# A change to a kernel

A Trainium2 kernel in Tile. Each change is traced through the code before it is run; then its result is given, and at the end why.

## The inputs

From the reference program:

~~~python
kernel_name = 'mk_seq_preln_d1_jaxref_r4_3aadac'
_drawn_inputs = setup_inputs
def setup_inputs(seed: int=0):
    np.random.seed(seed)
    _w = jnp.asarray
    def _L0_attn_setup():
        import jax, jax.numpy as jnp
        import numpy as np
        B, S, D = (4, 256, 512)
        H, G = (16, 2)
        HD = D // H
        def rotate_half(x):
            x1, x2 = (x[..., :x.shape[-1] // 2], x[..., x.shape[-1] // 2:])
            return jnp.concatenate([-x2, x1], axis=-1)
        key = jax.random.key(seed)
        ks = jax.random.split(key, 9)
        scale = 0.02
        return {'x': jax.random.normal(ks[0], (B, S, D), jnp.float32), 'wq': jax.random.normal(ks[1], (D, D), jnp.float32) * scale, 'bq': jnp.zeros((D,), jnp.float32), 'wk': jax.random.normal(ks[2], (D, G * HD), jnp.float32) * scale, 'bk': jnp.zeros((G * HD,), jnp.float32), 'wv': jax.random.normal(ks[3], (D, G * HD), jnp.float32) * scale, 'bv': jnp.zeros((G * HD,), jnp.float32), 'wo': jax.random.normal(ks[4], (D, D), jnp.float32) * scale, 'bo': jnp.zeros((D,), jnp.float32)}
    _L0_attn_in = _L0_attn_setup()
    def _L0_ffn_setup():
        import jax, jax.numpy as jnp
        import numpy as np
        E4M3_MAX = 448.0
        def _quant_e4m3(t):
            amax = jnp.max(jnp.abs(t)).astype(jnp.float32)
            scale = jnp.maximum(amax / E4M3_MAX, 1e-12)
            fp8 = (t.astype(jnp.float32) / scale).astype(jnp.float8_e4m3fn)
            return (fp8, scale)
        def _scaled_mm(a_fp8, b_fp8, sa, sb):
            acc = jnp.matmul(a_fp8.astype(jnp.float32), b_fp8.astype(jnp.float32))
            return (acc * (sa * sb)).astype(jnp.bfloat16)
        key = jax.random.key(seed)
        k1, k2 = jax.random.split(key)
        x = jax.random.normal(k1, (4, 512, 512), dtype=jnp.bfloat16)
        weight = (jax.random.normal(k2, (512, 512), dtype=jnp.bfloat16) * 0.02).astype(jnp.bfloat16)
        return {'x': x, 'weight': weight}
    _L0_ffn_in = _L0_ffn_setup()
    _d = {'L0_attn_x': _L0_attn_in['x'], 'L0_attn_wq': _L0_attn_in['wq'], 'L0_attn_bq': _L0_attn_in['bq'], 'L0_attn_wk': _L0_attn_in['wk'], 'L0_attn_bk': _L0_attn_in['bk'], 'L0_attn_wv': _L0_attn_in['wv'], 'L0_attn_bv': _L0_attn_in['bv'], 'L0_attn_wo': _L0_attn_in['wo'], 'L0_attn_bo': _L0_attn_in['bo'], 'L0_ffn_weight': _L0_ffn_in['weight']}
    _x0 = _d['L0_attn_x']
    _d['L0_attn_x'] = jax.random.normal(jax.random.fold_in(jax.random.key(seed), 1), (2, 2048, 512), dtype=_x0.dtype)
    del _x0
    return _d
def setup_inputs(seed=0):
    import zlib
    import numpy as np
    out = dict(_drawn_inputs(seed))
    spreads = {'L0_attn_bq': (0.0, 0.8),
     'L0_attn_bk': (0.0, 0.8),
     'L0_attn_bv': (0.0, 0.1),
     'L0_attn_bo': (0.0, 0.1)}
    factors = {'L0_attn_wq': 8.0, 'L0_attn_wk': 8.0, 'L0_attn_wv': 8.0}
    for name, (base, spread) in spreads.items():
        noise = np.random.default_rng([zlib.crc32(name.encode()), seed]).standard_normal(out[name].shape)
        drawn = base * np.exp(spread * noise) if base else spread * noise
        out[name] = jnp.asarray(drawn.astype(out[name].dtype))
    for name, factor in factors.items():
        out[name] = (out[name] * factor).astype(out[name].dtype)
    return out
~~~

## The kernel

This version passes the check below. Lines that stand in the diff are not repeated here, as marked.

~~~python
from contextlib import ExitStack
import concourse.bass as bass
import concourse.tile as tile
from concourse import bass_isa, mybir
from concourse._compat import with_exitstack
from concourse.masks import make_identity
F32 = mybir.dt.float32
F32R = mybir.dt.float32r
BF16 = mybir.dt.bfloat16
U32 = mybir.dt.uint32
AF = mybir.ActivationFunctionType
ALU = mybir.AluOpType
AX = mybir.AxisListType
P = 128
HEADS = 16
GROUPS = 2
HD = 32
TB = 512
NT = TB // P
EPS = 1e-5
E4M3_MAX = 448.0
@with_exitstack
def preln_attn_fp8_ffn_kernel(
    ctx: ExitStack,
    tc: tile.TileContext,
    x: bass.AP,
    wq: bass.AP,
    bq: bass.AP,
    wk: bass.AP,
    bk: bass.AP,
    wv: bass.AP,
    bv: bass.AP,
    wo: bass.AP,
    bo: bass.AP,
    w_ffn: bass.AP,
    cos_t: bass.AP,
    sin_t: bass.AP,
    rot_t: bass.AP,
    out: bass.AP,
):
    nc = tc.nc
    B, S, D = x.shape
    NB = S // TB
    NTS = S // P
    NKB = S // TB
    DC = D // P
    NBLK = B * NB
# ... lines 48 to 71 stand in the diff
        t = xpool.tile([P, NT, D], F32, tag="x", name=f"x_{name}_{n}")
        nc.sync.dma_start(t, x_in[n])
        return t
    x0 = load_x(0, "kv")
    wk_sb = const.tile([P, DC, KD], F32, tag="wk", name="wk_sb")
    nc.scalar.dma_start(wk_sb, wk.rearrange("(c p) n -> p c n", p=P))
    wv_sb = const.tile([P, DC, KD], F32, tag="wv", name="wv_sb")
    nc.scalar.dma_start(wv_sb, wv.rearrange("(c p) n -> p c n", p=P))
    rot_sb = const.tile([P, P], F32, tag="rot", name="rot_sb")
    nc.scalar.dma_start(rot_sb, rot_t)
    wq_sb = const.tile([P, DC, D], F32, tag="wq", name="wq_sb")
    nc.scalar.dma_start(wq_sb, wq.rearrange("(c p) n -> p c n", p=P))
    bq_sb = const.tile([P, DC], F32, tag="bq", name="bq_sb")
    bk_sb = const.tile([KD, 1], F32, tag="bk", name="bk_sb")
    with nc.allow_non_contiguous_dma(reason="biases onto partitions"):
        nc.scalar.dma_start(bq_sb, bq.rearrange("(c p) -> p c", p=P))
        nc.scalar.dma_start(bk_sb, bk.rearrange("(p o) -> p o", o=1))
    bv_sb = const.tile([P, KD], F32, tag="bv", name="bv_sb")
    nc.scalar.dma_start(bv_sb, bv.partition_broadcast(P))
    wo_sb = const.tile([P, DC, D], F32, tag="wo", name="wo_sb")
    nc.scalar.dma_start(wo_sb, wo.rearrange("(c p) n -> p c n", p=P))
    bo_sb = const.tile([P, D], F32, tag="bo", name="bo_sb")
    nc.scalar.dma_start(bo_sb, bo.partition_broadcast(P))
    ident = const.tile([P, P], F32, tag="ident", name="ident")
    make_identity(nc, ident)
    ident_bf = const.tile([P, P], BF16, tag="ident_bf", name="ident_bf")
    nc.vector.tensor_copy(ident_bf, ident)
    neg_half = const.tile([P, NT], F32, tag="neg_half", name="neg_half")
    nc.gpsimd.memset(neg_half, -0.5)
    ones = const.tile([P, HD], F32, tag="ones", name="ones")
    nc.gpsimd.memset(ones, 1.0)
    sel = const.tile([P, 4, P], F32R, tag="sel", name="sel")
# ... lines 104 to 121 stand in the diff
        nc.gpsimd.tensor_tensor(rstd, var, neg_half, ALU.pow)
    def quantized_scale(amax, scale, inv):
        whole = small.tile([P, 1], F32, tag="whole", name="whole")
        nc.gpsimd.partition_all_reduce(whole, amax, P, bass_isa.ReduceOp.max)
        nc.vector.tensor_scalar(scale, whole, 1.0 / E4M3_MAX, 1e-12, ALU.mult, ALU.max)
        nc.vector.reciprocal(inv, scale)
    def round_e4m3(dst, v, magic):
        nc.vector.tensor_scalar(
            magic.bitcast(U32), v.bitcast(U32), 0x7F800000, None, ALU.bitwise_and
        )
        nc.vector.tensor_scalar(magic, magic, 2.0**-6, 1.5 * 2.0**20, ALU.max, ALU.mult)
        nc.gpsimd.tensor_tensor(v, v, magic, ALU.add)
        nc.vector.tensor_tensor(dst, v, magic, ALU.subtract)
# ... lines 135 to 141 stand in the diff
    rstd1 = const.tile([P, NBLK, NT], F32, tag="rstd1", name="rstd1")
    def load_tables(n):
        blk = n % NB
        csb = cs.tile([P, 2, TB], F32, tag="cs", name=f"cs_{n}")
        nc.sync.dma_start(csb[:, 0, :], cos_t[:, blk * TB : (blk + 1) * TB])
# ... lines 147 to 153 stand in the diff
                xt[:, i, :],
                mean1[:, n, i : i + 1],
                rstd1[:, n, i : i + 1],
# ... lines 157 to 170 stand in the diff
        yield
        r = bank(f"r_{name}")
        nc.tensor.matmul(r[:rows], rot_sb[:rows, :rows], q[:rows], start=True, stop=True)
        u = t2(f"u_{name}")
        nc.vector.tensor_tensor(u[:rows], r[:rows], csb[:rows, 1, :], ALU.mult)
        nc.gpsimd.tensor_tensor(q[:rows], q[:rows], csb[:rows, 0, :], ALU.mult)
# ... lines 177 to 183 stand in the diff
        kS[0, g] = key_tile("kS", 0, g)
        dkS[0, g] = key_tile("dkS", 0, g)
        for b in range(1, B):
            for what, far in (("kS", kS_far), ("dkS", dkS_far)):
                far[b, g] = dram.tile(
                    [P, S], F32, tag=f"{what}_far_{b}_{g}", name=f"{what}_far_{b}_{g}"
                )
    def fetch_keys(what, b, g):
        near, far = (kS, kS_far) if what == "kS" else (dkS, dkS_far)
        near[b, g] = key_tile(what, b, g)
        nc.sync.dma_start(near[b, g].bitcast(F32), far[b, g])
    def project_kv(n, xt=None):
        b, blk = divmod(n, NB)
        if xt is None:
            xt = load_x(n, "kv")
            yield
            yield
        csb = load_tables(n)
        yield from layernorm_stats(xt, mean1[:, n, :], rstd1[:, n, :], f"1_{n}")
        yield
        xnT = wide.tile([P, DC, TB], F32, tag="xnT", name=f"xnT_kv_{n}")
        yield from normalized(n, xt, xnT, f"kv_{n}")
# ... lines 206 to 224 stand in the diff
                nc.tensor.matmul(
                    pv[:, :KD],
                    xnT[:, c, i * P : (i + 1) * P],
                    wv_sb[:, c, :],
                    start=(c == 0),
                    stop=(c == DC - 1),
                )
            nc.vector.tensor_tensor(
                vX[b][:, blk * NT + i, :, :],
                pv[:, :KD].rearrange("p (g d) -> p g d", g=GROUPS),
# ... lines 235 to 249 stand in the diff
                    part = (lo if r >= 2 else hi)[g * HD : (g + 1) * HD, :].bitcast(F32)
                    rows = slice(r * HD, (r + 1) * HD)
                    if b == 0:
                        nc.sync.dma_start(near[b, g][rows, cols].bitcast(F32), part)
                    else:
# ... lines 255 to 332 stand in the diff
    amax2 = const.tile([P, NBLK * NT], F32, tag="amax2", name="amax2")
    y_far = [
        dram.tile([P, NT, D], F32, tag=f"y_far_{n}", name=f"y_far_{n}") for n in range(NBLK)
# ... lines 336 to 357 stand in the diff
        yield from layernorm_stats(xt, mean2[:, n, :], rstd2[:, n, :], f"2_{n}")
        yield
        for i in range(NT):
            t = t2(f"xn2_{n}_{i}")
            nc.vector.tensor_scalar(
                t,
                xt[:, i, :],
                mean2[:, n, i : i + 1],
                rstd2[:, n, i : i + 1],
                ALU.subtract,
                ALU.mult,
            )
            nc.vector.tensor_reduce(
                amax2[:, n * NT + i : n * NT + i + 1], t, AX.X, ALU.max, apply_absolute_value=True
            )
            yield
# ... lines 374 to 390 stand in the diff
        quantized_scale(wmax1, w_scale, inv)
        yield
        for o in range(DC):
            v = t2(f"w_scaled_{o}")
            nc.vector.tensor_scalar(v, w[o], inv, None, ALU.mult)
            magic = t2(f"w_magic_{o}")
# ... lines 397 to 403 stand in the diff
            yield
# ... lines 405 to 440 stand in the diff
                next(queue[0])
# ... lines 442 to 570 stand in the diff
    x_inv = small.tile([P, 1], F32, tag="x_inv", name="x_inv")
    quantized_scale(xmax, x_scale, x_inv)
    y_scale = small.tile([P, 1], F32, tag="y_scale", name="y_scale")
    nc.vector.tensor_tensor(y_scale, x_scale, w_scale, ALU.mult)
    for n in range(NBLK):
        yt = wide.tile([P, NT, D], F32, tag="attn", name=f"y_{n}", bufs=2)
        nc.sync.dma_start(yt, y_far[n])
        for half in range(NT // 2):
            v = ppool.tile([P, 2, D], F32, tag="p", name=f"v8_{n}_{half}")
            magic = ppool.tile([P, 2, D], F32, tag="p", name=f"magic_{n}_{half}")
            xq = ppool.tile([P, 2, D], BF16, tag="p", name=f"xq_{n}_{half}")
            for h in range(2):
                i = 2 * half + h
                nc.vector.tensor_scalar(
                    v[:, h, :],
                    yt[:, i, :],
                    mean2[:, n, i : i + 1],
                    rstd2[:, n, i : i + 1],
                    ALU.subtract,
                    ALU.mult,
                )
            nc.vector.tensor_scalar(v, v, x_inv, None, ALU.mult)
            round_e4m3(xq, v, magic)
            for h in range(2):
                i = 2 * half + h
                tp = ps_s.tile([P, DC, P], BF16, tag="s", name=f"xtp_{n}_{i}")
                for c in range(DC):
# ... lines 598 to 604 stand in the diff
                    )
                y = w2.tile([P, D], BF16, tag="w2", name=f"y_{n}_{i}")
                nc.scalar.activation(y, py, AF.Copy, scale=y_scale)
                nc.gpsimd.tensor_tensor(yt[:, i, :], yt[:, i, :], y, ALU.add)
        nc.sync.dma_start(y_out[n], yt)
_INS = [
    "L0_attn_x",
    "L0_attn_wq",
    "L0_attn_bq",
    "L0_attn_wk",
    "L0_attn_bk",
    "L0_attn_wv",
    "L0_attn_bv",
    "L0_attn_wo",
    "L0_attn_bo",
    "L0_ffn_weight",
]
_OUTS = [((2, 2048, 512), "float32")]
def _tables(seq):
    import numpy as np
    exponent = np.arange(0, HD, 2, dtype=np.float32) / np.float32(HD)
    inv_freq = np.float32(1.0) / np.power(np.float64(2500), exponent).astype(np.float32)
    freqs = np.outer(inv_freq, np.arange(seq, dtype=np.float32)).astype(np.float32)
    freqs = np.tile(freqs, (P // (HD // 2), 1))
    rot = np.zeros((P, P), np.float32)
    for m in range(P):
        lower = m % HD < HD // 2
        rot[m + HD // 2 if lower else m - HD // 2, m] = -1.0 if lower else 1.0
    return {"cos": np.cos(freqs), "sin": np.sin(freqs), "rot": rot}
def kernel(**inputs):
    import numpy as _np
    import concourse.bacc as _bacc
    import concourse.tile as _tile
    from concourse import mybir as _mybir
    from concourse.bass_utils import run_bass_kernel_spmd as _run
    nc = _bacc.Bacc("TRN2", target_bir_lowering=False, num_devices=1)
    arrays, args = {}, []
    given = {name: inputs[name] for name in _INS}
    given.update(_tables(inputs["L0_attn_x"].shape[1]))
    for name, a in given.items():
        a = _np.ascontiguousarray(a)
        arrays[f"in_{name}_dram"] = a
        args.append(nc.dram_tensor(f"in_{name}_dram", a.shape, _mybir.dt.from_np(a.dtype), kind="ExternalInput").ap())
    for i, (shape, dtype) in enumerate(_OUTS):
        dt = _mybir.dt.from_np(_np.dtype(dtype))
        args.append(nc.dram_tensor(f"out_{i}_dram", shape, dt, kind="ExternalOutput").ap())
    with _tile.TileContext(nc) as tc:
        preln_attn_fp8_ffn_kernel(tc, *args)
    r = _run(nc, [arrays], core_ids=[0])
    return r.results[0]["out_0_dram"]
~~~

## The check

Each version is built for the chip and then run in the instruction-level simulator with its race detector on. The run must end, and the outputs must be finite and agree with the reference within bounds. A version can fail by a data race, a semaphore race, a deadlock, NaN or inf, wrong values, a read of memory that it has not written, or a refusal by the build. The simulator fills memory that was never written with NaN and refuses most reads of bytes that still belong to an earlier tile. Tile gives a tile its slot at its first write; tiles of one tag take their slots in the order in which the code first writes them, while other ready work may be reordered; a deadlock over slots is found when the kernel is built.

## Change 1, to the kernel above

~~~diff
--- before.py
+++ after.py
@@ -48,24 +48,41 @@
     QUADS = HEADS // 4
     KD = GROUPS * HD
     SCALE = 1.0 / HD
+    HB = 256
+    HT = HB // P
+    HALVES = TB // HB
+    ROUND = 4
+    ROUNDS = NTS // ROUND
+    LEAD = 3
     const = ctx.enter_context(tc.tile_pool(name="const", bufs=1))
     xpool = ctx.enter_context(tc.tile_pool(name="x", bufs=2))
     keys = ctx.enter_context(tc.tile_pool(name="keys", bufs=1))
     wide = ctx.enter_context(tc.tile_pool(name="wide", bufs=1))
-    ppool = ctx.enter_context(tc.tile_pool(name="p", bufs=6))
-    papool = ctx.enter_context(tc.tile_pool(name="pa", bufs=2))
+    ppool = ctx.enter_context(tc.tile_pool(name="p", bufs=8))
+    papool = ctx.enter_context(tc.tile_pool(name="pa", bufs=3))
     w2 = ctx.enter_context(tc.tile_pool(name="w2", bufs=6))
     cs = ctx.enter_context(tc.tile_pool(name="cs", bufs=1))
     small = ctx.enter_context(tc.tile_pool(name="small", bufs=4))
     dram = ctx.enter_context(tc.tile_pool(name="dram", bufs=1, space=bass.MemoryType.DRAM))
+    ps_t = ctx.enter_context(tc.tile_pool(name="ps_t", bufs=1, space=bass.MemoryType.PSUM))
     ps_s = ctx.enter_context(tc.tile_pool(name="ps_s", bufs=2, space=bass.MemoryType.PSUM))
-    ps_t = ctx.enter_context(tc.tile_pool(name="ps_t", bufs=2, space=bass.MemoryType.PSUM))
     ps_av = ctx.enter_context(tc.tile_pool(name="ps_av", bufs=1, space=bass.MemoryType.PSUM))
-    ps_sum = ctx.enter_context(tc.tile_pool(name="ps_sum", bufs=1, space=bass.MemoryType.PSUM))
+    ps_work = ctx.enter_context(tc.tile_pool(name="ps_work", bufs=1, space=bass.MemoryType.PSUM))
     def t2(name, dtype=F32):
         return w2.tile([P, TB], dtype, tag="w2", name=name)
-    def bank(name):
-        return ps_s.tile([P, TB], F32, tag="s", name=name)
+    spread = [0]
+    def bank(name, dtype=F32):
+        shape = [P, TB * 4 // mybir.dt.size(dtype)] if dtype != F32 else [P, TB]
+        if attending[0]:
+            return ps_work.tile(shape, dtype, tag="work", name=name)
+        spread[0] += 1
+        kind = spread[0] % 4
+        if kind < 2:
+            return ps_t.tile([P, TB], F32, tag="EO"[kind], name=name)
+        if kind == 2:
+            return ps_work.tile([P, TB], F32, tag="work", name=name)
+        return ps_av.tile([P, TB], F32, tag="av", name=name)
+    attending = [False]
     x_in = x.rearrange("b (n t p) d -> (b n) p t d", t=NT, p=P)
     y_out = out.rearrange("b (n t p) d -> (b n) p t d", t=NT, p=P)
     def load_x(n, name):
@@ -104,18 +121,16 @@
     nc.gpsimd.memset(sel.bitcast(F32), 0.0)
     for j in range(4):
         nc.gpsimd.memset(sel[j * HD : j * HD + 2, j, :].bitcast(F32), -1.0)
-    mrows = []
-    for k in range(2):
-        t = const.tile([P, TB], F32R, tag=f"mrow{k}", name=f"mrow{k}")
-        nc.gpsimd.memset(t.bitcast(F32), 0.0)
-        mrows.append(t)
+    mrow = const.tile([P, HB], F32R, tag="mrow", name="mrow")
+    nc.gpsimd.memset(mrow.bitcast(F32), 0.0)
     def layernorm_stats(src, mean, rstd, name):
         stats = small.tile([P, NT, 6], F32, tag="stats", name=f"stats_{name}")
         mv = small.tile([P, NT, 2], F32, tag="mv", name=f"mv_{name}")
         for i in range(NT):
             nc.vector.bn_stats(stats[:, i, :], src[:, i, :])
             nc.vector.bn_aggr(mv[:, i, :], stats[:, i, :])
-            yield
+            if i % 2:
+                yield
         var = small.tile([P, NT], F32, tag="var", name=f"var_{name}")
         nc.vector.tensor_scalar(var, mv[:, :, 1], EPS, None, ALU.add)
         nc.vector.tensor_copy(mean, mv[:, :, 0])
@@ -135,7 +150,7 @@
     def halves(src, rows, name):
         hi = t2(f"hi_{name}", F32R)
         lo = t2(f"lo_{name}", F32R)
-        nc.gpsimd.tensor_copy(hi[:rows], src)
+        nc.scalar.copy(hi[:rows], src)
         nc.gpsimd.tensor_tensor(lo[:rows], src, hi[:rows].bitcast(F32), ALU.subtract)
         return hi, lo
     mean1 = const.tile([P, NBLK, NT], F32, tag="mean1", name="mean1")
@@ -147,7 +162,7 @@
         nc.sync.dma_start(csb[:, 1, :], sin_t[:, blk * TB : (blk + 1) * TB])
         return csb
     def normalized(n, xt, xnT, name):
-        for i in range(NT):
+        def normalize(i):
             xn = t2(f"xn_{name}_{i}")
             nc.vector.tensor_scalar(
                 xn,
@@ -157,14 +172,24 @@
                 ALU.subtract,
                 ALU.mult,
             )
-            yield
+            return xn
+        xn = normalize(0)
+        yield
+        for i in range(NT):
+            ahead = normalize(i + 1) if i + 1 < NT else None
             tp = bank(f"tp_{name}_{i}")
             for c in range(DC):
                 nc.tensor.transpose(tp[:, c * P : (c + 1) * P], xn[:, c * P : (c + 1) * P], ident)
             nc.scalar.copy(
                 xnT[:, :, i * P : (i + 1) * P], tp.rearrange("p (c t) -> p c t", c=DC)
             )
-        yield
+            xn = ahead
+            yield
+    def product(dst, lhs, rhs):
+        for c in range(DC):
+            nc.tensor.matmul(dst, lhs(c), rhs(c), start=(c == 0), stop=(c == DC - 1))
+            if c < DC - 1:
+                yield
     def rope(dst, src, bias, rows, csb, name):
         q = t2(f"q_{name}")
         nc.scalar.activation(q[:rows], src[:rows], AF.Identity, bias=bias)
@@ -177,7 +202,7 @@
         nc.gpsimd.tensor_tensor(dst, u[:rows], q[:rows], ALU.add)
         yield
     kS, dkS, kS_far, dkS_far, vX = {}, {}, {}, {}, {}
-    k_before = {}
+    kx = const.tile([KD, HB + TB], F32, tag="kx", name="kx")
     def key_tile(what, b, g):
         return keys.tile([P, S], F32R, tag=f"{what}{g}", name=f"{what}_{b}_{g}")
     for g in range(GROUPS):
@@ -206,19 +231,12 @@
         if b not in vX:
             vX[b] = wide.tile([P, NTS, GROUPS, HD], F32, tag="vX", name=f"vX_{b}", bufs=2)
         pk = bank(f"pk_{n}")
-        for c in range(DC):
-            nc.tensor.matmul(
-                pk[:KD], wk_sb[:, c, :], xnT[:, c, :], start=(c == 0), stop=(c == DC - 1)
-            )
-        kx = wide.tile([KD, P + TB], F32, tag="kx", name=f"kx_{n}")
+        yield from product(pk[:KD], lambda c: wk_sb[:, c, :], lambda c: xnT[:, c, :])
         if blk == 0:
-            nc.gpsimd.memset(kx[:, :P], 0.0)
+            nc.gpsimd.memset(kx[:, :HB], 0.0)
         else:
-            nc.gpsimd.tensor_copy(kx[:, :P], k_before.pop(b))
-        yield from rope(kx[:, P:], pk, bk_sb, KD, csb, f"k_{n}")
-        if blk < NB - 1:
-            k_before[b] = small.tile([KD, P], F32, tag="k_before", name=f"k_before_{n}", bufs=1)
-            nc.gpsimd.tensor_copy(k_before[b], kx[:, TB:])
+            nc.gpsimd.tensor_copy(kx[:, :HB], kx[:, TB:])
+        yield from rope(kx[:, HB:], pk, bk_sb, KD, csb, f"k_{n}")
         for i in range(NT):
             pv = bank(f"pv_{n}_{i}")
             for c in range(DC):
@@ -235,15 +253,14 @@
                 bv_sb.rearrange("p (g d) -> p g d", g=GROUPS),
                 ALU.add,
             )
-            if i % 2:
-                yield
+            yield
         cols = slice(blk * TB, (blk + 1) * TB)
         for what, near, far in (("k", kS, kS_far), ("dk", dkS, dkS_far)):
             if what == "k":
-                src = kx[:, P:]
+                src = kx[:, HB:]
             else:
                 src = t2(f"dk_{n}")[:KD]
-                nc.gpsimd.tensor_tensor(src, kx[:, P:], kx[:, :TB], ALU.subtract)
+                nc.gpsimd.tensor_tensor(src, kx[:, HB:], kx[:, :TB], ALU.subtract)
             hi, lo = halves(src, KD, f"{what}_{n}")
             for g in range(GROUPS):
                 for r in range(4):
@@ -255,78 +272,74 @@
                         nc.sync.dma_start(far[b, g][rows, cols], part)
             yield
     q_raw = {}
-    def project_q(n, xt=None):
-        if xt is None:
-            xt = load_x(n, "q")
-            csb = load_tables(n)
-            yield
-            yield
-        else:
-            csb = load_tables(n)
+    def project_q(n):
+        xt = load_x(n, "q")
+        csb = load_tables(n)
+        yield
+        yield
         xnT = wide.tile([P, DC, TB], F32, tag="xnT", name=f"xnT_q_{n}")
         yield from normalized(n, xt, xnT, f"q_{n}")
         q = wide.tile([P, QUADS, TB], F32, tag="q", name=f"q_{n}", bufs=2)
         for m in range(QUADS):
             pq = bank(f"pq_{n}_{m}")
-            for c in range(DC):
-                nc.tensor.matmul(
-                    pq,
-                    wq_sb[:, c, m * P : (m + 1) * P],
-                    xnT[:, c, :],
-                    start=(c == 0),
-                    stop=(c == DC - 1),
-                )
-                if c == 1:
-                    yield
+            yield from product(
+                pq, lambda c, m=m: wq_sb[:, c, m * P : (m + 1) * P], lambda c: xnT[:, c, :]
+            )
             yield from rope(q[:, m, :], pq, bq_sb[:, m : m + 1], P, csb, f"q_{n}_{m}")
         q_raw[n] = q
-    units = [(n, quad) for n in range(NBLK) for quad in range(QUADS)]
+    quads = [(n, quad) for n in range(NBLK) for quad in range(QUADS)]
+    units = [(k, half) for k in range(len(quads)) for half in range(HALVES)]
     qst = {}
-    def stack_queries(u):
-        n, quad = units[u]
+    def stack_queries(k):
+        n, quad = quads[k]
         hi, lo = halves(q_raw[n][:, quad, :], P, f"q_{n}_{quad}")
-        qst[u] = []
+        qst[k] = []
         for j in range(4):
-            t = wide.tile([P, TB], F32R, tag=f"qst{j}", name=f"qst_{u}_{j}", bufs=3)
+            t = wide.tile([P, TB], F32R, tag=f"qst{j}", name=f"qst_{k}_{j}", bufs=2)
             for r in range(4):
                 part = (lo if r % 2 else hi)[j * HD : (j + 1) * HD, :].bitcast(F32)
                 nc.sync.dma_start(t[r * HD : (r + 1) * HD, :].bitcast(F32), part)
-            qst[u].append(t)
-    def group(u):
-        return units[u][1] // (QUADS // GROUPS)
-    parts = {}
-    def scores_for_maxima(u, order):
-        b = units[u][0] // NB
-        part = small.tile([P, NT, 4, NKB], F32, tag="part", name=f"part_{u}", bufs=2)
-        parts[u] = part
-        for i, kb, j in order:
-            s = bank(f"s_{u}_{i}_{kb}_{j}")
-            nc.tensor.matmul(
-                s,
-                qst[u][j][:, i * P : (i + 1) * P],
-                kS[b, group(u)][:, kb * TB : (kb + 1) * TB],
-                start=True,
-                stop=True,
-            )
-            nc.vector.tensor_reduce(part[:, i, j, kb : kb + 1], s, AX.X, ALU.max)
-            yield
+            qst[k].append(t)
+    def batch(k):
+        return quads[k][0] // NB
+    def group(k):
+        return quads[k][1] // (QUADS // GROUPS)
+    def scores_for_maxima():
+        for u, (k, half) in enumerate(units):
+            part = small.tile([P, HT, 4, NKB], F32, tag="part", name=f"part_{u}", bufs=3)
+            for i in range(HT):
+                for kb in range(NKB):
+                    for j in range(4):
+                        s = ps_s.tile([P, TB], F32, tag="s", name=f"s_{u}_{i}_{kb}_{j}")
+                        at = (half * HT + i) * P
+                        nc.tensor.matmul(
+                            s,
+                            qst[k][j][:, at : at + P],
+                            kS[batch(k), group(k)][:, kb * TB : (kb + 1) * TB],
+                            start=True,
+                            stop=True,
+                        )
+                        nc.vector.tensor_reduce(part[:, i, j, kb : kb + 1], s, AX.X, ALU.max)
+                        if j == 1:
+                            yield u
+                    if (i, kb) == (HT - 1, NKB - 1):
+                        mview = mrow.rearrange("p (i j r) -> p i j r", i=HT, j=4)
+                        mx = small.tile([P, HT, 4], F32, tag="mx", name=f"mx_{u}")
+                        nc.vector.tensor_reduce(mx, part, AX.X, ALU.max)
+                        nc.vector.tensor_copy(mview[:, :, :, 0], mx)
+                        nc.vector.tensor_tensor(
+                            mview[:, :, :, 1], mx, mview[:, :, :, 0].bitcast(F32), ALU.subtract
+                        )
+                    yield u
     maxima = {}
     def gather_maxima(u):
-        mrow = mrows[u % 2]
-        mview = mrow.rearrange("p (i j r) -> p i j r", i=NT, j=4)
-        mx = small.tile([P, NT, 4], F32, tag="mx", name=f"mx_{u}")
-        nc.vector.tensor_reduce(mx, parts.pop(u), AX.X, ALU.max)
-        nc.vector.tensor_copy(mview[:, :, :, 0], mx)
-        nc.vector.tensor_tensor(
-            mview[:, :, :, 1], mx, mview[:, :, :, 0].bitcast(F32), ALU.subtract
-        )
-        tp = bank(f"mtp_{u}")
-        for i in range(NT):
+        tp = ps_s.tile([P, TB], F32, tag="s", name=f"mtp_{u}")
+        for i in range(HT):
             nc.tensor.transpose(
                 tp[:, i * P : (i + 1) * P], mrow[:, i * P : (i + 1) * P].bitcast(F32), ident
             )
-        mT = wide.tile([P, TB], F32R, tag="mT", name=f"mT_{u}")
-        nc.scalar.copy(mT, tp)
+        mT = wide.tile([P, HB], F32R, tag="mT", name=f"mT_{u}")
+        nc.scalar.copy(mT, tp[:, :HB])
         maxima[u] = mT
     mean2 = const.tile([P, NBLK, NT], F32, tag="mean2", name="mean2")
     rstd2 = const.tile([P, NBLK, NT], F32, tag="rstd2", name="rstd2")
@@ -336,22 +349,14 @@
     ]
     def finish_block(n, attn):
         xt = load_x(n, "res")
-        for _ in range(9):
+        for _ in range(2):
             yield
         for i in range(NT):
             nc.gpsimd.tensor_tensor(xt[:, i, :], xt[:, i, :], bo_sb, ALU.add)
-        for i in range(NT):
             po = bank(f"po_{n}_{i}")
-            for c in range(DC):
-                nc.tensor.matmul(
-                    po,
-                    attn[:, c, i * P : (i + 1) * P],
-                    wo_sb[:, c, :],
-                    start=(c == 0),
-                    stop=(c == DC - 1),
-                )
-                if c == 1:
-                    yield
+            yield from product(
+                po, lambda c, i=i: attn[:, c, i * P : (i + 1) * P], lambda c: wo_sb[:, c, :]
+            )
             nc.vector.tensor_tensor(xt[:, i, :], po, xt[:, i, :], ALU.add)
             yield
         nc.sync.dma_start(y_far[n], xt)
@@ -374,17 +379,17 @@
     w_scale = const.tile([P, 1], F32, tag="w_scale", name="w_scale")
     wT = const.tile([P, DC, D], BF16, tag="wT", name="wT")
     def prepare_weight():
-        w = [w2.tile([P, D], BF16, tag="w2", name=f"w_ffn_{o}") for o in range(DC)]
+        w_all = xpool.tile([P, DC, D], BF16, tag="x", name="w_ffn")
+        w = [w_all[:, o, :] for o in range(DC)]
         wmax = small.tile([P, DC], F32, tag="wmax", name="wmax")
-        w_rows = w_ffn.rearrange("(c p) k -> c p k", p=P)
-        for o in range(DC):
-            nc.sync.dma_start(w[o], w_rows[o])
+        nc.sync.dma_start(w_all, w_ffn.rearrange("(c p) k -> p c k", p=P))
         yield
         yield
         for o in range(DC):
             nc.vector.tensor_reduce(
                 wmax[:, o : o + 1], w[o], AX.X, ALU.max, apply_absolute_value=True
             )
+            yield
         wmax1 = small.tile([P, 1], F32, tag="wmax1", name="wmax1")
         nc.vector.tensor_reduce(wmax1, wmax, AX.X, ALU.max)
         inv = const.tile([P, 1], F32, tag="winv", name="winv")
@@ -397,7 +402,7 @@
             round_e4m3(w[o], v, magic)
             yield
             yield
-            tp = ps_s.tile([P, DC, P], BF16, tag="s", name=f"wtp_{o}")
+            tp = ps_work.tile([P, DC, P], BF16, tag="work", name=f"wtp_{o}")
             for c in range(DC):
                 nc.tensor.transpose(tp[:, c, :], w[o][:, c * P : (c + 1) * P], ident_bf)
             nc.scalar.copy(wT[:, :, o * P : (o + 1) * P], tp)
@@ -405,36 +410,19 @@
     def run(steps):
         for _ in steps:
             pass
-    straight = [(i, kb, j) for kb in range(NKB) for i in range(NT) for j in range(4)]
-    by_rows = [(i, kb, j) for i in range(NT) for kb in range(NKB) for j in range(4)]
     run(project_kv(0, x0))
     run(project_q(0))
     stack_queries(0)
-    stack_queries(1)
-    first = scores_for_maxima(0, straight)
     for n in range(1, NB):
         run(project_kv(n))
-        for _ in range(NT * 4):
-            next(first)
-    run(first)
+    stack_queries(1)
+    scores = scores_for_maxima()
+    for _ in range(HT * NKB * 2):
+        next(scores)
     gather_maxima(0)
-    attns = {}
+    attending[0] = True
     queue = []
-    closing = []
     attn_of = {}
-    def enqueue(u):
-        n, quad = units[u]
-        blk = n % NB
-        if quad == 0 and n > 0:
-            queue.append(finish_block(n - 1, attn_of.pop(n - 1)))
-        if quad == 1 and n + 1 < NBLK:
-            queue.append(project_q(n + 1))
-        if n < NB and (u % 4 == 2 or u == 0) and u != NB * QUADS - 2:
-            later = NB + (0 if u == 0 else u // 4 + 1)
-            if later < NBLK:
-                queue.append(project_kv(later))
-        if u == NB * QUADS + 6:
-            queue.append(prepare_weight())
     def work():
         while queue:
             try:
@@ -442,129 +430,146 @@
                 return
             except StopIteration:
                 queue.pop(0)
-    def finish_heads(u, attn, av, sums):
-        n, quad = units[u]
-        nc.scalar.copy(attn[:, quad, :], av)
-        yield
-        yield
-        yield
-        inv = t2(f"inv_{u}")
-        nc.scalar.copy(inv, sums)
-        yield
-        for k in range(4):
-            piece = slice(k * P, (k + 1) * P)
-            nc.vector.reciprocal(inv[:, piece], inv[:, piece])
-            yield
-        nc.gpsimd.tensor_tensor(attn[:, quad, :], attn[:, quad, :], inv, ALU.mult)
-    behind = []
-    clock = 0
-    def values(u, kc, probs, av):
-        g = group(u)
-        b = units[u][0] // NB
-        for j in range(4):
-            nc.tensor.matmul(
-                av[j * HD : (j + 1) * HD, :],
-                vX[b][:, kc, g, :],
-                probs[j // 2][:, j % 2, :],
-                start=(kc == 0),
-                stop=(kc == NTS - 1),
-                tile_position=(0, j * HD),
-            )
-    def add_sums(kc, pair, sums):
-        for j in range(4):
-            nc.tensor.matmul(
-                sums[j * HD : (j + 1) * HD, :],
-                ones,
-                pair[j // 2][:, j % 2, :],
-                start=(kc == 1),
-                stop=(kc == NTS - 1),
-                tile_position=(0, j * HD),
-            )
+    def enqueue(u):
+        k, half = units[u]
+        n, quad = quads[k]
+        if half == 0 and quad == 0:
+            if n + 1 < NBLK:
+                queue.append(project_q(n + 1))
+            if NB + n < NBLK:
+                queue.append(project_kv(NB + n))
+            if n == NB:
+                queue.append(prepare_weight())
+        if half == 0:
+            if k + 1 < len(quads) and k + 1 not in qst:
+                while quads[k + 1][0] not in q_raw:
+                    work()
+                stack_queries(k + 1)
+            b = batch(k)
+            if b + 1 < B and n == (b + 1) * NB - 1:
+                if quad == 2:
+                    fetch_keys("kS", b + 1, 0)
+                    fetch_keys("dkS", b + 1, 0)
+            if b > 0 and n == b * NB and quad == 0:
+                fetch_keys("kS", b, 1)
+                fetch_keys("dkS", b, 1)
     finishing = []
-    for u, (n, quad) in enumerate(units):
-        b = n // NB
-        if quad == 0:
-            attn_of[n] = wide.tile([P, QUADS, TB], F32, tag="attn", name=f"attn_{n}", bufs=2)
-        enqueue(u)
-        if b + 1 < B:
-            left = (b + 1) * NB * QUADS - u
-            if left == 3:
-                fetch_keys("kS", b + 1, 0)
-            elif left == 2:
-                fetch_keys("dkS", b + 1, 0)
-            elif left == 1:
-                fetch_keys("kS", b + 1, 1)
-        if b > 0 and u == b * NB * QUADS:
-            fetch_keys("dkS", b, 1)
-        steps = scores_for_maxima(u + 1, by_rows) if u + 1 < len(units) else iter(())
-        g = group(u)
-        av = ps_av.tile([P, TB], F32, tag="av", name=f"av_{u}")
-        sums = ps_sum.tile([P, TB], F32, tag="sum", name=f"sums_{u}")
-        T = [ps_t.tile([P, 2, TB], F32, tag="t", name=f"T_{u}_{h}") for h in range(2)]
-        for j in range(4):
-            nc.tensor.matmul(
-                T[j // 2][:, j % 2, :], sel[:, j, :], maxima[u], start=True, stop=True
-            )
-        probs_before = None
-        for kc in range(NTS):
-            next(steps, None)
-            next(steps, None)
-            if kc in (0, 4, 8, 12):
-                next(steps, None)
-            probs = []
-            for h in range(2):
-                for j in range(2 * h, 2 * h + 2):
-                    nc.tensor.matmul(
-                        T[h][:, j % 2, :],
-                        dkS[b, g][:, kc * P : (kc + 1) * P],
-                        qst[u][j],
-                        start=False,
-                        stop=True,
-                        skip_group_check=True,
-                    )
-                p = ppool.tile([P, 2, TB], F32, tag="p", name=f"p_{u}_{kc}_{h}")
-                nc.scalar.activation(p, T[h], AF.Exp, scale=SCALE)
-                probs.append(p)
-            next(steps, None)
-            next(steps, None)
-            if kc == NTS - 1:
-                run(steps)
-                if u + 1 < len(units):
-                    gather_maxima(u + 1)
-            else:
-                if kc == 8 and u + 2 < len(units):
-                    while units[u + 2][0] not in q_raw:
+    def finish_heads(u, avs):
+        k, half = units[u]
+        n, quad = quads[k]
+        both = w2.tile([P, 2, HB], F32, tag="w2", name=f"both_{u}")
+        nc.scalar.copy(both, avs)
+        yield
+        for c in range(HB // P):
+            piece = both[:, 1, c * P : (c + 1) * P]
+            nc.vector.reciprocal(piece, piece)
+            yield
+        nc.gpsimd.tensor_tensor(
+            attn_of[n][:, quad, half * HB : (half + 1) * HB], both[:, 0, :], both[:, 1, :], ALU.mult
+        )
+        if quad == QUADS - 1 and half == HALVES - 1:
+            queue.append(finish_block(n, attn_of.pop(n)))
+    def step_finishing():
+        for f in list(finishing):
+            if next(f, "end") == "end":
+                finishing.remove(f)
+    def columns(u, chunks, probs, pairs, avs):
+        k, half = units[u]
+        for kc, p in zip(chunks, probs):
+            for j in range(4):
+                nc.tensor.matmul(
+                    avs[j * HD : (j + 1) * HD, 0, :],
+                    vX[batch(k)][:, kc, group(k), :],
+                    p[:, j, :],
+                    start=(kc == 0),
+                    stop=(kc == NTS - 1),
+                    tile_position=(0, j * HD),
+                    skip_group_check=True,
+                )
+        for i, pa in enumerate(pairs):
+            for j in range(4):
+                nc.tensor.matmul(
+                    avs[j * HD : (j + 1) * HD, 1, :],
+                    ones,
+                    pa[:, j, :],
+                    start=False,
+                    stop=(chunks[-1] == NTS - 1 and i == len(pairs) - 1),
+                    tile_position=(0, j * HD),
+                    skip_group_check=True,
+                )
+    def add_pair(u, kc, a, b):
+        pa = papool.tile([P, 4, HB], F32, tag="pa", name=f"pa_{u}_{kc}")
+        nc.gpsimd.tensor_tensor(pa, a, b, ALU.add)
+        return pa
+    def close_round(before):
+        u, r, chunks, probs, pairs = before
+        if r == 0:
+            avs_of[u] = ps_av.tile([P, 2, HB], F32, tag="av", name=f"avs_{u}")
+        columns(u, chunks, probs, pairs, avs_of[u])
+        if r == ROUNDS - 1:
+            f = finish_heads(u, avs_of.pop(u))
+            next(f)
+            finishing.append(f)
+    avs_of = {}
+    before = None
+    with tc.manual_schedule():
+        for _ in range(LEAD):
+            next(scores)
+        for u, (k, half) in enumerate(units):
+            n, quad = quads[k]
+            if half == 0 and quad == 0:
+                attn_of[n] = wide.tile(
+                    [P, QUADS, TB], F32, tag="attn", name=f"attn_{n}", bufs=2
+                )
+            enqueue(u)
+            banks = [
+                ps_t.tile([P, 4, HB], F32, tag="EO"[parity], name=f"T_{u}_{parity}")
+                for parity in range(2)
+            ]
+            for r in range(ROUNDS):
+                chunks = list(range(r * ROUND, (r + 1) * ROUND))
+                probs, pairs = [], []
+                for slot, kc in enumerate(chunks):
+                    T = banks[kc % 2]
+                    if kc < 2:
+                        for j in range(4):
+                            nc.tensor.matmul(
+                                T[:, j, :],
+                                sel[:, j, :],
+                                maxima[u],
+                                start=(j % 2 == 0),
+                                stop=True,
+                                skip_group_check=True,
+                            )
+                    for j in range(4):
+                        nc.tensor.matmul(
+                            T[:, j, :],
+                            dkS[batch(k), group(k)][:, kc * P : (kc + 1) * P],
+                            qst[k][j][:, half * HB : (half + 1) * HB],
+                            start=False,
+                            stop=True,
+                            skip_group_check=True,
+                        )
+                    p = ppool.tile([P, 4, HB], F32, tag="p", name=f"p_{u}_{kc}")
+                    nc.scalar.activation(p, T, AF.Exp, scale=SCALE)
+                    probs.append(p)
+                    next(scores, None)
+                    step_finishing()
+                    if slot == 1:
+                        pairs.append(add_pair(u, kc, *probs[:2]))
+                    if slot in (1, 2) or (slot == 3 and n < NB):
                         work()
-                    stack_queries(u + 2)
-                work()
-            for item in [f for f in behind if f[0] <= clock]:
-                item[1]()
-                behind.remove(item)
-            behind.append((clock + 1, lambda a=(u, kc, probs, av): values(*a)))
-            if kc % 2:
-                pair = []
-                for h in range(2):
-                    pa = papool.tile([P, 2, TB], F32, tag="pa", name=f"pa_{u}_{kc}_{h}")
-                    nc.gpsimd.tensor_tensor(pa, probs_before[h], probs[h], ALU.add)
-                    pair.append(pa)
-                behind.append((clock + 3, lambda a=(kc, pair, sums): add_sums(*a)))
-            probs_before = probs
-            for f in list(finishing):
-                if f[0] <= clock and next(f[1], "end") == "end":
-                    finishing.remove(f)
-            clock += 1
-        finishing.append((clock, finish_heads(u, attn_of[n], av, sums)))
-    while behind or finishing:
-        for item in [f for f in behind if f[0] <= clock]:
-            item[1]()
-            behind.remove(item)
-        for f in list(finishing):
-            if f[0] <= clock and next(f[1], "end") == "end":
-                finishing.remove(f)
-        clock += 1
-    while queue:
-        work()
-    run(finish_block(NBLK - 1, attn_of.pop(NBLK - 1)))
+                    if r == ROUNDS - 1 and slot == 3 and u + 1 < len(units):
+                        gather_maxima(u + 1)
+                if before is not None:
+                    close_round(before)
+                pairs.append(add_pair(u, kc, *probs[2:]))
+                before = (u, r, chunks, probs, pairs)
+        close_round(before)
+        while finishing:
+            step_finishing()
+        while queue:
+            work()
     xmax = small.tile([P, 1], F32, tag="xmax", name="xmax")
     nc.vector.tensor_reduce(xmax, amax2, AX.X, ALU.max)
     x_scale = small.tile([P, 1], F32, tag="x_scale", name="x_scale")
@@ -598,7 +603,7 @@
                     nc.tensor.transpose(tp[:, c, :], xq[:, h, c * P : (c + 1) * P], ident_bf)
                 xqT = w2.tile([P, DC, P], BF16, tag="w2", name=f"xqT_{n}_{i}")
                 nc.scalar.copy(xqT, tp)
-                py = ps_t.tile([P, D], F32, tag="t", name=f"py_{n}_{i}")
+                py = ps_t.tile([P, D], F32, tag="EO"[i % 2], name=f"py_{n}_{i}")
                 for c in range(DC):
                     nc.tensor.matmul(
                         py, xqT[:, c, :], wT[:, c, :], start=(c == 0), stop=(c == DC - 1)
~~~

### Trace

1. Hunks in order.
 - Constants and pools: `p` goes 6 to 8 slots, `pa` 2 to 3. PSUM pools become `ps_t` (tags E, O), `ps_s`, `ps_av`, `ps_work`, and `bank` spreads its tiles until `attending[0]` is set.
 - One `mrow` of 256 columns. `layernorm_stats` yields half as often.
 - `halves` copies on ScalarE. `normalized` looks one tile ahead. `product` is new.
 - `kx` becomes a const tile with a 256-column prefix, and `dk` is a difference over 256 positions.
 - `project_q` and `stack_queries` change, with `qst` at 2 slots. `scores_for_maxima` becomes one long generator, and `gather_maxima` works on half blocks.
 - `finish_block` and `prepare_weight` are re-stepped.
 - The main loop is rewritten in rounds of four chunks under `tc.manual_schedule()`. `py` uses tags E/O.

2. PSUM space. E and O hold `[P, 4, HB]` F32, 4096 B, so two banks each: 4. `s` has two slots of one bank: 2. `av` is `[P, 2, 256]` F32, 2048 B: 1. `work`: 1. The total is 8 of 8, and it fits.

3. SBUF space, bytes per partition.
 - const: wk, wv 2048; rot 512; wq 8192; bq, bk 64; bv 256; wo 8192; bo 2048; identities 768; neg_half 32; ones 128; sel 2048; mrow 1024; kx 3072; five 128-byte statistics tiles 640; w_scale and winv 64; wT 4096. Sum 33184.
 - x 16384; keys 32768.
 - wide: xnT 8192, vX 8192, q 16384, qst 16384, mT 1024, attn 16384 = 66560.
 - p 32768; pa 12288; w2 12288; cs 4096; small about 2048.
 - Total 212384, against about 212,800. The same sum for the old code is 212640 (qst 24576, p 24576, pa 8192, mrows 4096, mT 2048, kx 2560, small about 2816). The new version is 256 B smaller than one that builds.

4. The telescoped scores. Is a 256-wide difference right for two banks? `T = banks[kc % 2]`, so E collects chunks 0, 2, 4 and so on. Chunk 2 adds k[256:384]-k[0:128], which turns chunk 0's scores into chunk 2's. Chunks 0 and 1 subtract the prefix zeroed by `memset(kx[:, :HB], 0.0)`. Across blocks, `kx[:, TB:]` is columns 512..767, the last 256 keys, copied to 0..255 without overlap before `rope` rewrites 256..767. Blocks 0..3 run first and 4..7 pass one at a time through the queue, so a single `kx` is never shared between two open generators. It closes.

5. Written bits in T. `start=(j % 2 == 0)`: j=0 and j=1 share one bank, j=2 and j=3 the next. j=0 clears the bank over all quadrants and writes columns 0..255. j=1 without start finds clear bits and overwrites. The order j=0 then j=1 on TensorE is what the Trainium skill's PSUM page permits for disjoint columns. The later `dkS` matmuls accumulate on set bits, and the ScalarE read changes no bit.

6. Written bits in `avs`. Values use columns 0..255 with `start=(kc == 0)`; sums use 256..511 with `start=False`. In round 0 `columns` issues all four chunks' values first, so each quadrant j is cleared at kc=0. The first pair's sum then overwrites and the second adds. Rounds 1..3 have no start. Eight pair sums cover 16 chunks, and each pair is added once: `probs[:2]` at slot 1, `probs[2:]` after the slot loop.

7. Slots of `p`, `pa`, `av`. Round r-1's four probabilities live until `close_round(before)` at the end of round r: 4+4 = 8 slots, and the ninth write comes afterwards. `pa`: two from the earlier round plus slot 1's makes 3; the fourth is created after `close_round` has read two. `avs_u` is read by `nc.scalar.copy(both, avs)` inside its last `close_round`, before round 0 of u+1 is closed. No slot waits on a later instruction.

8. The score generator. Yields per unit: 2 rows × 4 blocks × 2 = 16. Before the loop, 16 steps finish unit 0 and fill `mrow`; `gather_maxima(0)` reads it; then `LEAD` adds 3. Each unit advances 16, so unit u+1's `mrow` write falls at slot 13 of unit u, and `gather_maxima(u + 1)` runs after slot 16. The generator stands only 3 steps into u+2 then, so `mrow` is intact. `mT_u` is read at kc 0 and 1, before `mT_{u+1}` is written. With HT=2 the view has r=32, so transposed row 32j+r matches `sel`.

9. `qst` with two slots. `stack_queries(k+1)` at (k, half 0) takes k-1's slot, whose last reader was unit (k-1, 1). Scores first need `qst[k+1]` in the last three steps of unit (k, 0), after stacking. It closes.

10. Are batch 1's keys written before `fetch_keys("kS", 1, 0)` at n=3, quad 2? Steps must be counted.
 - `project_q`: 2 + normalized 5 + 4×(3 + 2) = 27.
 - `project_kv`: 2 + stats 2 + 1 + 5 + 3 + rope 2 + values 4 + k/dk 2 = 21.
 - `finish_block`: 2 + 16 + 2 + 1 + 4 = 25.
 - Each unit with n<4 calls `work()` 3×4 = 12 times, 96 per block, against 73 steps, so n=3 starts with an empty queue.
 - Queue at n=3: project_q(4), project_kv(7); finish_block(2) arrives behind them. Four units give 48 calls, and 27+21 = 48. `work` pops an ended generator and steps the next in the same call, so call 28 is kv's first yield and call 48 its 21st. The `dk` far writes precede that last yield.
 So every far write is issued just before the fetch, with nothing to spare, and the DRAM tile dependence orders them.

11. Key slots. At k=14 group 0's old keys have no reader left: the scores stand in (14, 1), group 1. Batch 1 group 1 is fetched at k=16, after scores for (15, 1) and after unit (15, 1)'s `dkS` matmuls. Its first score reader is at the end of unit (17, 0). It closes.

12. Later blocks get 8 calls per unit, 64 per block. n=4 holds 27 + prepare_weight 19 + 25 = 71, so 7 carry over; by then finish_block(3) has done 18 steps, its last `attn` read. n=5 holds 7+27+25 = 59. `q_raw[n+1]` is ready before quad 3, and the `while` loop would force it otherwise. `attn` slots are free before reuse. The tail drains `finishing`, then `queue`, including finish_block(7).

13. `w2` with 6 slots. The queue head keeps at most about three tiles (xn and ahead; dk, hi, lo), `both` one, `stack_queries` two. In rotation, rope's `q` is followed at most by hi, lo, `both` and u before its last read. `work` and `cs` serve one generator at a time, and so does `xnT`. In `prepare_weight`, `w_all` in tag x is bf16, as its DRAM source is.

14. Operands. The GpSimd additions (`add_pair`, the final product) read SBUF only. ScalarE reads `avs` and T from PSUM. `nc.scalar.copy` into an F32R `hi` has the form used for `mT`. `mtp` writes columns 0..255 and only `tp[:, :HB]` is read. No fault. The behaviour of `tc.manual_schedule()` itself is not printed; with code order as the order, every wait above looks backward.

15. Weighing. No fault was found. The riskiest new access is the read of `far[b, g]` at n=3, quad 2, closed by `if slot in (1, 2) or (slot == 3 and n < NB)`, which gives exactly the 48 steps needed. Next is SBUF space, smaller than before. The forecast is that the version passes.

Verdict before the run: it passes the check (chance of passing: 84 in 100).

### Result

The version passed the check. It also gave the right result on a Trainium2 chip.

## Why change 1 passed

A near version deadlocked:

~~~text
DeadlockException: Deadlock detected!
Tile pa_1_15_1599 (needed by I-1600, InstTensorTensor from kernel.py::502) is waiting for a slot of tag 'pa' of pool 'pa' (bufs=3); all of that tag's slots are held by pa_1_11_1504, pa_1_13_1535, pa_1_9_1449.
Tile mtp_2_1570 (needed by I-1571, InstMatmult from kernel.py::338) is waiting for a slot of tag 'work' of pool 'ps_work' (bufs=1); all of that tag's slots are held by pq_1_3_1555.
If the tiles on a line above must be live at the same time, raise bufs= for their tag or give some of them another tag.
  line 656, in kernel: with _tile.TileContext(nc) as tc:
~~~

From that version to this one:

~~~diff
--- before.py
+++ after.py
@@ -334,5 +334,5 @@
     maxima = {}
     def gather_maxima(u):
-        tp = bank(f"mtp_{u}")
+        tp = ps_s.tile([P, TB], F32, tag="s", name=f"mtp_{u}")
         for i in range(HT):
             nc.tensor.transpose(
~~~

The near version broke at the PSUM slot of `mtp`. Once `attending[0] = True`, every `bank(...)` tile shares tag `work`, which has one slot. `product` yields after each of its first three matmuls, so a `pq` or `po` tile stays open across `work()` calls. Its last matmuls and its reader come later in the code. `gather_maxima(u + 1)` runs between two such calls.

In the near version it took `bank(f"mtp_{u}")`. The message shows `mtp_2` waiting for `work`, held by `pq_1_3`. Under `tc.manual_schedule()` TensorE issues in code order, and the matmuls that finish `pq_1_3` are emitted after the transposes of `mtp_2`, so the slot cannot come free. The `pa` line is likely a consequence. `pa_1_15` needs `close_round` to release `pa_1_9` and `pa_1_11`, and those matmuls are also emitted after `mtp_2`.

Here `tp = ps_s.tile([P, TB], F32, tag="s", name=f"mtp_{u}")` takes a tag whose every user in the main loop is read at once: each score tile by the `tensor_reduce` before the next `yield`, and `mtp` by `nc.scalar.copy(mT, tp[:, :HB])`. No `s` tile is left open over a yield.

The rule is that, under `tc.manual_schedule()`, where a tile of a one-slot tag is left open at a yield, a new tile of that tag must not be written while the matmuls that finish the open tile, or its last reader, stand behind that write, or behind work that waits for it, in an engine's order. It follows from the code and the message.

The trace in hindsight. The forecast was right.

The nearest step to the real risk is step 13, "`work` and `cs` serve one generator at a time". That is true only because `mtp` uses tag `s`, which the step does not say. Step 7 tested `p`, `pa` and `av` slots. Steps 8 and 14 treated `mtp` by order and columns, not by slot. Step 15 therefore named another place, the far key writes, as riskiest; its count of 27 + 21 = 48 calls holds.

Step 14 leaned on the unprinted behaviour of `tc.manual_schedule()`. The pass settles that the slots free in time and that the space fits. The chip run gave the right result.

To carry over. When work is split into generators whose PSUM tile stays open across yields, check that nothing run between two steps asks for the same single-slot tag, helpers such as `bank` included.
